# A change to a kernel

A Trainium2 kernel in raw Bass. Each change is traced through the code before it is run; then its result is given, and at the end why.

## The inputs

From the reference program:

~~~python
kernel_name = 'mk_macaron_d1_jaxref_r8_71a774'
~~~

The reference program's inputs, by name, type and shape:

~~~text
L0_attn_x: float32 [2, 2048, 256]
L0_attn_conv_w: float32 [3, 256, 192]
L0_attn_conv_b: float32 [192]
L0_attn_wq: float32 [64, 8, 64]
L0_attn_bq: float32 [8, 64]
L0_attn_wk: float32 [64, 8, 64]
L0_attn_bk: float32 [8, 64]
L0_attn_wv: float32 [64, 8, 64]
L0_attn_bv: float32 [8, 64]
L0_attn_wo: float32 [8, 64, 64]
L0_attn_bo: float32 [64]
L0_attn_proj_w: float32 [64, 256]
L0_attn_proj_b: float32 [256]
L0_ffn_gate_up_proj: float32 [8, 352, 256]
L0_ffn_down_proj: float32 [8, 256, 176]
L0_ffn_router_w: float32 [8, 256]
~~~

## The kernel

This version passes the check below. Parts that the changes do not touch are left out, as marked.

~~~python
from contextlib import ExitStack
import numpy as np
import concourse.bass as bass
from concourse import mybir
ALU = mybir.AluOpType
ACT = mybir.ActivationFunctionType
AX = mybir.AxisListType
F32 = mybir.dt.float32
F32R = mybir.dt.float32r
BF16 = mybir.dt.bfloat16
I32 = mybir.dt.int32
P = 128
BATCH, SEQ, D = 2, 2048, 256
TOKENS = BATCH * SEQ
TILES = TOKENS // P
DC = D // P
E, TOPK = 8, 2
H = 176
GU = 2 * H
HW = H // 2
HC = ((0, HW), (HW, HW))
EW = DC * GU + 2 * D
SLOT_TILES = (TOPK * TOKENS + E * (P - 1)) // P
SLOT_TILES += SLOT_TILES % 2
# ... lines 25 to 30 stand in the diff
GROUPS = TILES // GROUP
BATCHED = 4
EPS = 1e-5
# ... lines 34 to 39 stand in the diff
    def did(self, instruction):
        instruction.then_inc(self.sem, 1)
        self.n += 1
    def wait(self):
        self.eng.wait_ge(self.sem, self.loop + self.n)
    def enter(self, var, per_round):
        self.n0, self.per_round = self.n, per_round
        self.loop = var * per_round
# ... lines 48 to 53 stand in the diff
    with ctx:
        def sb(name, shape, dt=F32):
            return ctx.enter_context(nc.sbuf_tensor(name, shape, dt))
        def pb(name, banks):
            return ctx.enter_context(nc.psum_tensor(name, [P, 512 * banks], F32))
        def sem(name):
            return ctx.enter_context(nc.semaphore(name))
        x_sb = sb("x_sb", [P, TILES * D])
        h_ring = sb("h_ring", [P, GROUP, D])
# ... lines 63 to 75 stand in the diff
        ident_bf = sb("ident_bf", [P, P], BF16)
        before_bf = sb("before_bf", [P, P], BF16)
# ... lines 78 to 84 left out
        zeros = sb("zeros", [P, TILES * E])
        keep = sb("keep", [P, TILES])
        stats = sb("stats", [P, GROUP, 6])
        mv = sb("mv", [P, GROUP, 2])
# ... lines 89 to 106 stand in the diff
        eadj = sb("eadj", [P, E])
        slot = sb("slot", [P, TOPK, TILES])
# ... lines 109 to 152 stand in the diff
        F = pb("F", 1)
        SS = pb("SS", 2)
        G = pb("G", 1)
        loaded = sem("loaded")
        made = sem("made")
# ... lines 158 to 165 stand in the diff
        last = {n: sem(f"last_{n}") for n in "g0 g1 g2 g3 combined gate".split()}
        x_in = [sem(f"x_in{g}") for g in range(GROUPS)]
        R = [dict() for _ in range(2)]
        for L in range(2):
            for n in ("logits", "picked", "diff", "expd", "counted", "tiles", "lanes", "numbered", "tabled", "table", "gate_pool",
                      "staged", "g0", "g1", "g2", "g3", "rowsT", "rowsT_hi", "rowsT_lo", "gu", "silu",
                      "hid", "hidT", "hidT_hi", "hidT_lo",
# ... lines 173 to 186 stand in the diff
        out_rows = out.rearrange("b s d -> (b s) d").rearrange("(i p) d -> p i d", p=P)
        x_view = x_sb[:, :].rearrange("p (i d) -> p i d", d=D)
        w_view = w_lo[:, :].rearrange("p (e n) -> p e n", n=EW)
# ... lines 190 to 204 stand in the diff
            if not isinstance(n, int) or n > 0:
                eng.wait_ge(sem, n)
        FIRST_TURN, LOOP_FROM, LOOP_TO, LAST_TURN = -PRE - 1, 4, TILES - PRE - 1, TILES + POST
        def turns(eng, turn, chain=None, per=0):
            for i in range(FIRST_TURN, LOOP_FROM):
                turn(i, i % 2)
            with eng.Fori(0, (LOOP_TO - LOOP_FROM) // 2) as j:
                if chain:
                    chain.enter(j, per)
                for u in range(2):
                    turn(LOOP_FROM + 2 * j + u, u)
            if chain:
                chain.leave((LOOP_TO - LOOP_FROM) // 2)
            for i in range(LOOP_TO, LAST_TURN):
                turn(i, i % 2)
# ... lines 220 to 227 left out
                step(s, s, 0)
        def is_tile(s):
# ... lines 230 to 235 stand in the diff
        @block.sync
        def _(sp):
# ... lines 238 to 258 left out
            def store_y(L):
# ... lines 260 to 262 left out
                with sp.Fori(0, SLOT_TILES // RING) as j:
                    for u in range(RING):
                        sp.wait_ge(r["y_sb"], RING * j + u + 1 + 2)
                        sp.dma_start(y_dram[bass.ds((RING * j + u) * P, P), :], y_sb[:, u, :]
                                     ).then_inc(r[f"st{u}"], 16)
                for u in range(RING):
# ... lines 269 to 274 stand in the diff
            store_second()
# ... lines 276 to 285 left out
        def _(pool):
            made_n = [0]
            def const_step(ins):
                ins.then_inc(made, 1)
                made_n[0] += 1
                pool.wait_ge(made, made_n[0])
# ... lines 292 to 305 left out
            const_step(pool.memset(keep[:, :], 1.0))
# ... lines 307 to 319 stand in the diff
                    for p in range(2):
                        pool.wait_ge(r["tiles"], 2 * j + p + 1)
                        for k in range(TOPK):
                            ins = pool.tensor_tensor(
# ... lines 324 to 351 left out
                        pool.sem_inc(z["gate"], 1)
# ... lines 353 to 357 left out
            def attention():
                t = T
                def turn(i, u):
# ... lines 361 to 366 left out
                    if there(b):
# ... lines 368 to 370 left out
                        pool.wait_ge(t["stage"], b + 1)
                        pool.sem_inc(t["gate"], 1)
                        for k in range(TOPK):
                            pool.indirect_dma_start(
# ... lines 375 to 381 stand in the diff
            end_phase(pool, 1)
# ... lines 383 to 392 left out
        def _(a):
            def experts(r):
                a.sem_inc(r["rowsT_hi"], 2)
                a.sem_inc(r["hidT_hi"], 2)
                a.sem_inc(r["y_sb"], 2)
# ... lines 398 to 426 left out
            def attention():
                t = T
                def turn(i, u):
# ... lines 430 to 452 stand in the diff
                        after(a, t["logits"], b)
                        a.activation(hT_sb[:, 0, :], A[:, D:2 * D], ACT.Copy).then_inc(t["hrT_sb"], 1)
                    if there(i + 1):
# ... lines 456 to 458 left out
                        for h in range(NH):
                            e = a.activation(pr[:, q, h, :], SS[:, h * P:(h + 1) * P], ACT.Exp,
# ... lines 461 to 467 stand in the diff
                a.preload_act_table(ACT.Copy)
                with a.Fori(0, TILES // 2) as j:
                    for p in range(2):
                        a.wait_ge(first["transposed"], 2 * j + p + 1)
                        a.activation(hT_sb[:, p, :], (A, B)[p][:, 0:D], ACT.Copy).then_inc(first["copied"], 1)
            def difference(r):
                a.wait_ge(r["diff"], 1)
                a.activation(wtmp[:, 0, :], wtmp[:, 1, :], ACT.Exp).then_inc(r["expd"], 1)
# ... lines 476 to 482 stand in the diff
            experts(R[0])
# ... lines 484 to 491 left out
        def _(v):
            st = Steps(v, dve)
# ... lines 494 to 497 left out
            v.wait_ge(const, 3)
            v.tensor_scalar(erank[:, :], iota_f[:, 0:E], -float(E), None, ALU.add).then_inc(const, 1)
            v.tensor_scalar(number[:, :], iota_f[:, 0:TILES], float(P), part_f[:, 0:1], ALU.mult, ALU.add
# ... lines 501 to 519 stand in the diff
                    for u in range(GROUP):
                        st.did(v.bn_stats(stats[:, u, :], x_tile(GROUP * g + u)))
                    st.wait()
                    v.sem_inc(passed_dve, 1)
                    for u in range(GROUP):
                        st.did(v.bn_aggr(mv[:, u, :], stats[:, u, :]))
# ... lines 526 to 532 stand in the diff
                        if g:
                            v.wait_ge(first["transposed"], GROUP * (g - 1) + u + 1)
                        v.tensor_scalar(h_ring[:, u, :], x_tile(GROUP * g + u), mv[:, u, 0:1],
                                        rstd[:, u:u + 1], ALU.subtract, ALU.mult).then_inc(first["normed"], 1)
            def add_experts(z, t, q, rows_in):
                v.wait_ge(z[f"g{q}"], rows_in)
                for k in range(TOPK):
                    st.did(v.scalar_tensor_tensor(out=x_tile(t), in0=yg[:, q, k, :], scalar=wts[:, k, bass.ds(t, 1)],
                                                  in1=x_tile(t), op0=ALU.mult, op1=ALU.add))
                    st.wait()
                v.sem_inc(z["combined"], 1)
            def last_sum():
                v.sem_inc(last["combined"], PAIRS)
# ... lines 546 to 551 left out
            def route(L, from_psum):
# ... lines 553 to 603 left out
                with v.Fori(0, TILES // BATCHED // 2) as j:
                    for p in range(2):
                        v.wait_ge(r["tabled"], 2 * j + p + 1)
                        at = bass.ds((2 * j + p) * BATCHED, BATCHED)
                        for where, onehot, width, done in ((stile, tile_oh, SLOT_TILES, "tiles"),
                                                           (slane, lane_oh, P, "lanes")):
                            for k in range(TOPK):
                                ins = v.tensor_tensor(
# ... lines 612 to 628 left out
                v.sem_inc(r["hid"], 2)
                v.sem_inc(r["rowsT_lo"], 2)
                v.sem_inc(r["hidT_lo"], 2)
# ... lines 632 to 653 left out
            def attention():
                t = T
                def stats_of(b, col):
                    st.did(v.bn_stats(stats[:, col, :], x_tile(b)))
                    st.wait()
                    v.sem_inc(passed_dve, 1)
                    st.did(v.bn_aggr(mv4[:, col, :], stats[:, col, :]))
                def turn(i, u):
                    if there(i):
                        v.wait_ge(t["exp"], i + 1)
# ... lines 664 to 696 stand in the diff
                        st.did(v.tensor_reduce(nmax[:, q, :], SS[:, :].rearrange("p (h s) -> p h s", s=P), AX.X,
# ... lines 698 to 728 stand in the diff
                        v.tensor_copy(lg[:, bass.ds(b, 1), :].rearrange("p a e -> p (a e)"), G[:, P:P + E]
# ... lines 730 to 739 stand in the diff
            route(0, True)
# ... lines 741 to 751 left out
        def _(pe):
            held_regs = [pe.alloc_register(f"weights_held{u}") for u in range(2)]
            next_regs = [pe.alloc_register(f"weights_next{u}") for u in range(RING)]
            def weights_vo():
# ... lines 756 to 762 stand in the diff
                    pe.wait_ge(z["normed"], t + 1)
# ... lines 764 to 768 left out
                def logits(p, t):
# ... lines 770 to 801 left out
            def experts(r):
# ... lines 803 to 865 left out
                with pe.Fori(0, ROUNDS) as j:
                    at = [held(reg) for reg in held_regs + next_regs]
# ... lines 868 to 873 left out
                at = [held(reg) for reg in held_regs + next_regs]
                for u in range(2, 2 + RING):
                    s = RING * ROUNDS + u
# ... lines 877 to 914 stand in the diff
                            x = pe.transpose(CC[:, h * P:(h + 1) * P], pr[:, u, h, :], ident[:, :])
                        x.then_inc(t["prT"], 1)
# ... lines 917 to 923 stand in the diff
                        x.then_inc(t["xT"], 1)
                    if there(i - POST):
                        b, q = i - POST, (u + POST) % 2
# ... lines 927 to 969 stand in the diff
            pe.wait_ge(const, 5)
            first_router()
# ... lines 972 to 978 stand in the diff
            weights_vo()
            pe.wait_ge(const, 6)
# ... lines 981 to 986 left out
def kernel(**inputs):
# ... lines 988 to 990 left out
    from concourse.bass_utils import run_bass_kernel_spmd as _run
# ... lines 992 to 998 stand in the diff
        "wvT": _np.concatenate([a["L0_attn_wv"].transpose(2, 1, 0), a["L0_attn_bv"].T.reshape(KD, NH, 1)], 2),
# ... lines 1000 to 1021 left out
~~~

## The check

Each version is built for the chip and then run in the instruction-level simulator with its race detector on. The run must end, and the outputs must be finite and agree with the reference within bounds. A version can fail by a data race, a semaphore race, a deadlock, NaN or inf, wrong values, a read of memory that it has not written, or a refusal by the build. The simulator fills memory that was never written with NaN and refuses most reads of bytes that still belong to an earlier tile. The race detector takes semaphore waits and drains, with what follows from them, as order. Queue order serves between TensorE's matmuls and transposes, except in the row-tile case below; on another engine it does not order a compute instruction's write after an earlier compute instruction's read, whatever the distance. It also counts as data races, when nothing orders them, two engines on one PSUM bank and 32-partition quadrant, reads included; two matmuls from different row tiles of one tiling mode into one bank and quadrant; and two Pool instructions in which different Q7 cores both read or both write the same 16 partitions, the cores being counted from each operand's start partition. A wait on an engine's compute instruction covers its earlier compute instructions. Most reads of SBUF or PSUM bytes last written under another tensor's name are refused, padding included.

## Change 1, to the kernel above

~~~diff
--- before.py
+++ after.py
@@ -25,6 +25,9 @@
 TAPS, W = 3, 64
 NH, KD = 8, 64
 SCALE = float(KD) ** -0.5
+CW = TAPS * 3 * W + W
+V_AT = TAPS * 2 * W
+V_END = TAPS * 3 * W
 HEAD_AT = [4 * (h % 2) + h // 2 for h in range(NH)]
 PRE, POST = 5, 3
 GROUP = 8
@@ -34,6 +37,12 @@
 MAGIC = 12582912.0
 RSQRT_SEED = float(0x5F3759DF)
 MASKED = -1e9
+class Overlay:
+    def __init__(self, tensor):
+        self.tensor, self.at = tensor, 0
+    def take(self, rows, n, width):
+        first, self.at = self.at, self.at + n * width
+        return self.tensor[0:rows, first:self.at].rearrange("p (n w) -> p n w", w=width)
 class Steps:
     def __init__(self, eng, sem):
         self.eng, self.sem, self.n, self.loop = eng, sem, 0, 0
@@ -48,6 +57,19 @@
     def leave(self, rounds):
         assert self.n == self.n0 + self.per_round, (self.n - self.n0, self.per_round)
         self.n, self.loop = self.n0 + rounds * self.per_round, 0
+NEWTON = 1 + 3 * 4
+def newton(eng, st, va, g, t):
+    st.did(eng.tensor_scalar(g.bitcast(I32), va.bitcast(I32), -0.5, RSQRT_SEED, ALU.mult, ALU.add))
+    st.wait()
+    for _ in range(3):
+        st.did(eng.tensor_tensor(t, g, g, ALU.mult))
+        st.wait()
+        st.did(eng.tensor_tensor(t, t, va, ALU.mult))
+        st.wait()
+        st.did(eng.tensor_scalar(t, t, -0.5, 1.5, ALU.mult, ALU.add))
+        st.wait()
+        st.did(eng.tensor_tensor(g, g, t, ALU.mult))
+        st.wait()
 def macaron_kernel(nc, x, conv_w, conv_b, wq, wk, wvT, wo, bq, bk, bo, proj_w, proj_b, gupT, dpT, rwT,
                    out, h_dram, y_dram):
     ctx = ExitStack()
@@ -63,13 +85,15 @@
         w_lo = sb("w_lo", [P, E * EW])
         w_hi = sb("w_hi", [P, E * EW], F32R)
         rw_sb = sb("rw_sb", [P, DC * E])
-        conv_sb = sb("conv_sb", [P, TAPS * DC, 3 * W])
+        conv_lo = sb("conv_lo", [P, DC, CW], F32R)
+        conv_hi = sb("conv_hi", [P, DC, CW], F32R)
         convb_sb = sb("convb_sb", [P, 2])
-        wq_sb = sb("wq_sb", [W + 1, NH * KD])
-        wk_sb = sb("wk_sb", [W + 1, NH * KD])
+        wqk_lo = sb("wqk_lo", [W + 1, 2, NH * KD], F32R)
+        wqk_hi = sb("wqk_hi", [W + 1, 2, NH * KD], F32R)
         wvT_sb = sb("wvT_sb", [KD, NH, W + 1])
         wo_sb = sb("wo_sb", [KD, NH, W])
-        vo_sb = sb("vo_sb", [W + 1, NH * W])
+        wvo_hi = sb("wvo_hi", [W + 1, NH * W], F32R)
+        wvo_lo = sb("wvo_lo", [W + 1, NH * W], F32R)
         bo_sb = sb("bo_sb", [W, 1])
         proj_sb = sb("proj_sb", [W + 1, D])
         ident = sb("ident", [P, P])
@@ -89,18 +113,21 @@
         var = sb("var", [P, GROUP])
         rstd = sb("rstd", [P, GROUP])
         nt = sb("nt", [P, GROUP])
+        shared = sb("shared", [P, 2752])
+        shared_r = sb("shared_r", [P, 2048], F32R)
         hT_sb = sb("hT_sb", [P, 2, D])
         lg = sb("lg", [P, TILES, E])
-        lg2 = sb("lg2", [P, TILES, E])
-        tmp = sb("tmp", [P, TILES, E])
+        in_routing = Overlay(shared)
+        lg2 = in_routing.take(P, TILES, E)
+        tmp = in_routing.take(P, TILES, E)
         top = sb("top", [P, TOPK, TILES])
         pick = sb("pick", [P, TOPK, TILES])
         oh = sb("oh", [P, TOPK, TILES, E])
         sel_bf = sb("sel_bf", [P, TILES * E], BF16)
         wts = sb("wts", [P, TOPK, TILES])
         wtmp = sb("wtmp", [P, 2, TILES])
-        tot = sb("tot", [P, E, TILES])
-        cum = sb("cum", [P, E, TILES])
+        tot = in_routing.take(P, E, TILES)
+        cum = in_routing.take(P, E, TILES)
         ecnt = sb("ecnt", [P, E])
         etil = sb("etil", [P, E])
         etcum = sb("etcum", [P, E])
@@ -109,44 +136,54 @@
         stile = sb("stile", [P, TOPK, TILES])
         slane = sb("slane", [P, TOPK, TILES])
         slot_i = sb("slot_i", [P, TOPK, TILES], I32)
-        eidw = sb("eidw", [1, SLOT_TILES, E])
+        eidw = in_routing.take(1, SLOT_TILES, E)
         eidf = sb("eidf", [1, SLOT_TILES])
         at_i = sb("at_i", [1, SLOT_TILES + 2], I32)
         pr = sb("pr", [P, 2, NH, P])
         number = sb("number", [P, TILES])
         lane_oh = pr[:, :, :, :].rearrange("p b (k n) s -> p b k n s", k=TOPK)
-        tile_oh = h_ring[:, :, :].rearrange("p i d -> p (i d)")[:, 0:2 * TOPK * BATCHED * SLOT_TILES].rearrange(
-            "p (b k n s) -> p b k n s", b=2, k=TOPK, n=BATCHED)
+        tile_oh = in_routing.take(P, 2 * TOPK * BATCHED, SLOT_TILES).rearrange("p (b k n) s -> p b k n s", b=2, k=TOPK)
         tok_i = sb("tok_i", [P, SLOT_TILES], I32)
         RING = 4
         PAIRS = 4
         stage = sb("stage", [P, 2, RING], I32)
-        rows = sb("rows", [P, RING, D])
-        rowsT_hi = sb("rowsT_hi", [P, 2, D], F32R)
-        rowsT_lo = sb("rowsT_lo", [P, 2, D], F32R)
-        gate = sb("gate", [P, 2, H])
-        hid = sb("hid", [P, 2, H])
-        hidT_hi = sb("hidT_hi", [HW, 2, 2 * P], F32R)
-        hidT_lo = sb("hidT_lo", [HW, 2, 2 * P], F32R)
-        y_sb = sb("y_sb", [P, RING, D])
+        in_experts, in_experts_r = Overlay(shared), Overlay(shared_r)
+        rows = in_experts.take(P, RING, D)
+        rowsT_hi = in_experts_r.take(P, 2, D)
+        rowsT_lo = in_experts_r.take(P, 2, D)
+        gate = in_experts.take(P, 2, H)
+        hid = in_experts.take(P, 2, H)
+        hidT_hi = in_experts_r.take(HW, 2, 2 * P)
+        hidT_lo = in_experts_r.take(HW, 2, 2 * P)
+        y_sb = in_experts.take(P, RING, D)
         cstage = sb("cstage", [P, PAIRS, TOPK], I32)
         yg = sb("yg", [P, PAIRS, TOPK, D])
-        xT = sb("xT", [P, 2, DC, P + TAPS - 1])
-        qT = sb("qT", [W + 1, P])
-        kT = sb("kT", [W + 1, P])
-        vT = sb("vT", [W + 1, P])
-        qh = sb("qh", [P, 512])
-        kh = sb("kh", [P, 512])
-        vo = sb("vo", [P, 2, 512])
+        in_attention, in_attention_r = Overlay(shared), Overlay(shared_r)
+        qh_hi = in_attention_r.take(P, 1, 512)[:, 0, :]
+        qh_lo = in_attention_r.take(P, 1, 512)[:, 0, :]
+        kh_hi = in_attention_r.take(P, 1, 512)[:, 0, :]
+        kh_lo = in_attention_r.take(P, 1, 512)[:, 0, :]
+        vo = in_attention.take(P, 2, 512)
+        prT = in_attention.take(P, NH, P)
+        ha = in_attention.take(P, 2, D)
+        xT_hi = sb("xT_hi", [P, 2, DC, P + TAPS - 1], F32R)
+        xT_lo = sb("xT_lo", [P, 2, DC, P + TAPS - 1], F32R)
+        vtap = sb("vtap", [W, P])
+        qkv = sb("qkv", [W, 3, P])
+        qkv_hi = sb("qkv_hi", [W + 1, 3, P], F32R)
+        qkv_lo = sb("qkv_lo", [W + 1, 3, P], F32R)
         nmax = sb("nmax", [P, 2, NH])
         psums = sb("psums", [P, 2, NH])
         prec = sb("prec", [P, 2, NH])
-        prT = sb("prT", [P, NH, P])
-        mha = sb("mha", [P, W])
         mhaT = sb("mhaT", [W + 1, P])
-        ha = sb("ha", [P, 2, D])
         hr = sb("hr", [P, 2, D])
         mv4 = sb("mv4", [P, 4, 2])
+        var4 = sb("var4", [P, 4])
+        nt4 = sb("nt4", [P, 4])
+        rstd4 = sb("rstd4", [P, 4])
+        shift4 = sb("shift4", [P, 4])
+        conv_in = yg[:, :, :, :].rearrange("p n k d -> p (n k d)")[:, 0:DC * V_END].rearrange("p (c n) -> p c n", c=DC)
+        wqk_in = h_ring[0:W + 1, :, :].rearrange("p i d -> p (i d)")[:, 0:2 * NH * KD].rearrange("p (a n) -> p a n", a=2)
         A = pb("A", 1)
         B = pb("B", 1)
         CC = pb("CC", 2)
@@ -158,8 +195,9 @@
         const = sem("const")
         phase = sem("phase")
         dve = sem("dve")
-        act = sem("act")
+        pool_steps = sem("pool_steps")
         wprep = sem("wprep")
+        late = sem("late")
         high = sem("high")
         low = sem("low")
         first = {n: sem(f"first_{n}") for n in "normed transposed copied stored".split()}
@@ -173,14 +211,15 @@
                       "y", "y_sb", "st0", "st1", "st2", "st3"):
                 R[L][n] = sem(f"r{L}_{n}")
         T = {n: sem(f"a_{n}") for n in (
-            "g0", "g1", "gate", "stage", "combined", "normed", "xT", "hrT", "xT_sb", "hrT_sb", "halo", "qk", "v",
-            "qkv_sb", "qh", "kh", "vh", "qh_sb", "kh_sb", "vo_sb", "scores", "max", "exp", "rec", "norm", "prT",
-            "prT_a", "prT_d", "mha", "mha_sb", "mhaT", "mhaT_sb", "out", "logits", "res", "lg", "routed", "stored0", "stored1")}
+            "g0", "g1", "gate", "stage", "combined", "moments", "rstd", "normed", "xT", "hrT", "xT_hi", "xT_lo",
+            "hrT_sb", "halo", "conv", "qkv", "qkv_hi", "qkv_lo", "qh", "kh", "vh", "qh_hi", "kh_hi", "heads", "vo",
+            "scores", "max", "exp", "rec", "norm", "prT", "prT_even", "prT_odd", "mha", "mhaT", "out", "logits", "res",
+            "lg", "routed", "stored0", "stored1")}
         written = sem("written")
         rw_in = sem("rw_in")
         final = sem("final")
         passed_dve = sem("passed_dve")
-        passed_pe = sem("passed_pe")
+        passed_pool = sem("passed_pool")
         ENGINES = 5
         block = ctx.enter_context(nc.Block())
         x_rows = x.rearrange("b s d -> (b s) d").rearrange("(i p) d -> p i d", p=P)
@@ -190,15 +229,20 @@
         loads = [(w_view[:, :, 0:DC * GU], gupT)]
         loads += [(w_view[0:HW, :, DC * GU + c * D:DC * GU + (c + 1) * D], dpT[o:o + w, :, :])
                   for c, (o, w) in enumerate(HC)]
-        loads += [(conv_sb[:, :, :], conv_w), (convb_sb[:, 0:1], conv_b[0:2 * W, :]),
-                  (convb_sb[0:W, 1:2], conv_b[2 * W:3 * W, :]), (wq_sb[0:W, :], wq), (wq_sb[W:W + 1, :], bq),
-                  (wk_sb[0:W, :], wk), (wk_sb[W:W + 1, :], bk), (wvT_sb[:, :, :], wvT),
+        loads += [(conv_in, conv_w), (convb_sb[:, 0:1], conv_b[0:2 * W, :]),
+                  (convb_sb[W:2 * W, 1:2], conv_b[2 * W:3 * W, :]), (wvT_sb[:, :, :], wvT),
                   (wo_sb[:, :, :], wo), (bo_sb[:, :], bo), (proj_sb[0:W, :], proj_w), (proj_sb[W:W + 1, :], proj_b)]
-        N_CONST = 10 + BATCH + 4
+        late_loads = [(wqk_in[0:W, 0, :], wq), (wqk_in[W:W + 1, 0, :], bq), (wqk_in[0:W, 1, :], wk),
+                      (wqk_in[W:W + 1, 1, :], bk)]
+        N_CONST = 10 + BATCH + 4 + 1 + 2 * DC
         def weight_parts():
             for e in range(E):
                 for rows_of, cols in ((P, slice(e * EW, e * EW + DC * GU)), (HW, slice(e * EW + DC * GU, (e + 1) * EW))):
-                    yield w_lo[0:rows_of, cols], w_hi[0:rows_of, cols]
+                    yield w_lo[0:rows_of, cols], w_hi[0:rows_of, cols], w_lo[0:rows_of, cols].bitcast(F32R)
+            for c in range(DC):
+                yield conv_in[:, c, :], conv_hi[:, c, 0:V_END], conv_lo[:, c, 0:V_END]
+            for n in range(2):
+                yield wqk_in[:, n, :], wqk_hi[:, n, :], wqk_lo[:, n, :]
         def x_tile(t):
             return x_sb[:, bass.ds(t * D, D)]
         def after(eng, sem, n):
@@ -230,6 +274,8 @@
             return not isinstance(s, int) or 0 <= s < SLOT_TILES
         def there(b):
             return not isinstance(b, int) or 0 <= b < TILES
+        def upto(n):
+            return min(n, TILES) if isinstance(n, int) else n
         def end_phase(eng, k):
             eng.drain().then_inc(phase, 1)
             eng.wait_ge(phase, ENGINES * (k + 1))
@@ -269,6 +315,8 @@
                     sp.wait_ge(r[f"st{u}"], 16 * (SLOT_TILES // RING + 1))
             store_first()
             end_phase(sp, 0)
+            for dst, src in late_loads:
+                sp.dma_start(dst, src).then_inc(late, 16)
             end_phase(sp, 1)
             store_y(0)
             end_phase(sp, 2)
@@ -307,13 +355,19 @@
             for b in range(1, BATCH + 1):
                 edge = b * TILES // BATCH - 1
                 const_step(pool.memset(keep[:, edge:edge + 1], 0.0))
-            for t in (qT, kT, vT, mhaT):
-                const_step(pool.memset(t[W:W + 1, :], 1.0))
+            const_step(pool.memset(mhaT[W:W + 1, :], 1.0))
+            const_step(pool.memset(qkv[:, :, :], 1.0))
+            const_step(pool.tensor_copy(qkv_hi[W:W + 1, :, :], qkv[0:1, :, :]))
+            const_step(pool.memset(qkv[:, :, :], 0.0))
+            const_step(pool.tensor_copy(qkv_lo[W:W + 1, :, :], qkv[0:1, :, :]))
+            for c in range(DC):
+                for part in (conv_hi, conv_lo):
+                    const_step(pool.tensor_copy(part[:, c, V_END:], zeros[:, 0:W]))
             assert made_n[0] == N_CONST
             def low_parts():
-                for n, (whole, hi) in enumerate(weight_parts()):
+                for n, (whole, hi, lo) in enumerate(weight_parts()):
                     pool.wait_ge(high, n + 1)
-                    pool.tensor_tensor(whole.bitcast(F32R), whole, hi.bitcast(F32), ALU.subtract).then_inc(low, 1)
+                    pool.tensor_tensor(lo, whole, hi.bitcast(F32), ALU.subtract).then_inc(low, 1)
             def numbers(L):
                 r = R[L]
                 with pool.Fori(0, TILES // BATCHED // 2) as j:
@@ -375,7 +429,21 @@
                                 out=yg[:, q, k, :], out_offset=None, in_=y_dram[:, :],
                                 in_offset=bass.IndirectOffsetOnAxis(ap=cstage[:, q, k:k + 1], axis=0)
                             ).then_inc(t[f"g{q}"], 16)
-                turns(pool, turn)
+                    if u == 1:
+                        pool.wait_ge(t["moments"], i - FIRST_TURN + 1)
+                        after(pool, t["normed"], upto(i + 4))
+                        after(pool, t["routed"], upto(i - 2))
+                        pool.sem_inc(passed_pool, 1)
+                        steps.did(pool.tensor_scalar(var4[:, :], mv4[:, :, 1], EPS, None, ALU.add))
+                        steps.wait()
+                        newton(pool, steps, var4[:, :], rstd4[:, :], nt4[:, :])
+                        steps.did(pool.tensor_tensor(shift4[:, :], mv4[:, :, 0], rstd4[:, :], ALU.mult))
+                        steps.wait()
+                        steps.did(pool.tensor_scalar(shift4[:, :], shift4[:, :], -1.0, None, ALU.mult))
+                        steps.wait()
+                        pool.sem_inc(t["rstd"], 2)
+                steps = Steps(pool, pool_steps)
+                turns(pool, turn, steps, 3 + NEWTON)
             end_phase(pool, 0)
             low_parts()
             numbers(0)
@@ -430,23 +498,45 @@
                     if there(i + 1):
                         b, q = i + 1, (u + 1) % 2
                         a.wait_ge(t["qh"], b + 1)
-                        a.activation(qh[:, :], CC[:, 0:512], ACT.Copy, scale=SCALE).then_inc(t["qh_sb"], 1)
+                        a.activation(qh_hi, CC[:, 0:512], ACT.Copy, scale=SCALE).then_inc(t["qh_hi"], 1)
+                        a.wait_ge(t["kh"], b + 1)
+                        a.activation(kh_hi, CC[:, 512:1024], ACT.Copy).then_inc(t["kh_hi"], 1)
                         a.wait_ge(t["vh"], b + 1)
-                        a.activation(vo[:, q, :], F[:, :], ACT.Copy).then_inc(t["vo_sb"], 1)
+                        a.activation(vo[:, q, :], F[:, :], ACT.Copy).then_inc(t["vo"], 1)
+                    if u == 0 and (there(i + 4) or there(i - POST) or there(i - POST + 1)):
+                        a.wait_ge(t["rstd"], i - FIRST_TURN)
+                        for b, dst, done, col in ((i + 3, ha, t["normed"], 0), (i - POST, hr, t["routed"], 2)):
+                            for k in range(2):
+                                if not there(b + k):
+                                    continue
+                                if col == 0:
+                                    after(a, t["xT"], b + k - 1)
+                                    place = 1 - k
+                                else:
+                                    after(a, t["hrT"], b + k - 1)
+                                    after(a, t[f"stored{k}"], 8 * (b - 1 if k == 0 else b + 1))
+                                    place = k
+                                a.activation(dst[:, place, :], x_tile(b + k), ACT.Identity,
+                                             bias=shift4[:, col + k:col + k + 1],
+                                             scale=rstd4[:, col + k:col + k + 1]).then_inc(done, 1)
+                    if there(i + 2):
+                        a.wait_ge(t["qkv"], i + 3)
+                        a.activation(qkv_hi[0:W, :, :], qkv[:, :, :], ACT.Copy).then_inc(t["qkv_hi"], 1)
                     if there(i):
                         a.wait_ge(t["prT"], i + 1)
-                        a.activation(prT[:, 0:4, :], CC[:, 0:512].rearrange("p (h n) -> p h n", h=4),
-                                     ACT.Copy).then_inc(t["prT_a"], 1)
+                        for half, done in enumerate(("prT_even", "prT_odd")):
+                            a.activation(prT[:, 4 * half:4 * half + 4, :],
+                                         CC[:, 512 * half:512 * (half + 1)].rearrange("p (h n) -> p h n", h=4),
+                                         ACT.Copy).then_inc(t[done], 1)
                     if there(i + 3):
                         b, q = i + 3, (u + 3) % 2
                         a.wait_ge(t["xT"], b + 1)
                         if there(i - POST):
                             a.wait_ge(t["hrT"], i - POST + 1)
-                        after(a, t["qk"], b - 1)
-                        after(a, t["v"], b - 1)
+                        after(a, t["conv"], b - 1)
                         after(a, t["halo"], b - 1)
-                        a.activation(xT[:, q, :, TAPS - 1:], A[:, 0:D].rearrange("p (c n) -> p c n", c=DC),
-                                     ACT.Copy).then_inc(t["xT_sb"], 1)
+                        a.activation(xT_hi[:, q, :, TAPS - 1:], A[:, 0:D].rearrange("p (c n) -> p c n", c=DC),
+                                     ACT.Copy).then_inc(t["xT_hi"], 1)
                     if there(i - POST):
                         b = i - POST
                         a.wait_ge(t["hrT"], b + 1)
@@ -461,7 +551,7 @@
                                              bias=nmax[:, q, h:h + 1], accum_out=psums[:, q, h:h + 1])
                         e.then_inc(t["exp"], 1)
                 a.wait_ge(wprep, 1)
-                a.activation(vo_sb[:, :], A[0:W + 1, :], ACT.Copy).then_inc(wprep, 1)
+                a.activation(wvo_hi[:, :], A[0:W + 1, :], ACT.Copy).then_inc(wprep, 1)
                 a.preload_act_table(ACT.Exp)
                 turns(a, turn)
             def first_copies():
@@ -476,7 +566,9 @@
             a.sem_inc(first["copied"], 2)
             first_copies()
             end_phase(a, 0)
-            for whole, hi in weight_parts():
+            for n, (whole, hi, _) in enumerate(weight_parts()):
+                if n == 2 * E + DC:
+                    a.wait_ge(late, 16 * len(late_loads))
                 a.activation(hi, whole, ACT.Copy).then_inc(high, 1)
             difference(R[0])
             end_phase(a, 1)
@@ -501,19 +593,6 @@
                             ).then_inc(const, 1)
             v.wait_ge(const, 5)
             v.memset(at_i[:, :], 0)
-            def newton(cols):
-                va, g, t = var[:, 0:cols], rstd[:, 0:cols], nt[:, 0:cols]
-                st.did(v.tensor_scalar(t.bitcast(I32), va.bitcast(I32), 1, None, ALU.logical_shift_right))
-                st.wait()
-                st.did(v.tensor_scalar(g.bitcast(I32), t.bitcast(I32), -1.0, RSQRT_SEED, ALU.mult, ALU.add))
-                st.wait()
-                for _ in range(3):
-                    st.did(v.tensor_tensor(t, g, g, ALU.mult))
-                    st.wait()
-                    st.did(v.scalar_tensor_tensor(out=t, in0=t, scalar=-0.5, in1=va, op0=ALU.mult, op1=ALU.mult))
-                    st.wait()
-                    st.did(v.scalar_tensor_tensor(out=g, in0=t, scalar=1.5, in1=g, op0=ALU.add, op1=ALU.mult))
-                    st.wait()
             def first_norm():
                 for g in range(GROUPS):
                     v.wait_ge(x_in[g], 16)
@@ -526,7 +605,7 @@
                     st.wait()
                     st.did(v.tensor_scalar(var[:, :], mv[:, :, 1], EPS, None, ALU.add))
                     st.wait()
-                    newton(GROUP)
+                    newton(v, st, var[:, :], rstd[:, :], nt[:, :])
                     if g:
                         v.wait_ge(first["stored"], 16 * g)
                     for u in range(GROUP):
@@ -664,33 +743,37 @@
                         v.reciprocal(prec[:, u, :], psums[:, u, :]).then_inc(t["rec"], 1)
                     if there(i + 2):
                         b, q = i + 2, u
-                        v.wait_ge(t["xT_sb"], b + 1)
-                        after(v, t["qk"], b)
-                        after(v, t["v"], b)
-                        v.tensor_scalar(xT[:, 1 - q, :, 0:TAPS - 1], xT[:, q, :, P:P + TAPS - 1],
-                                        keep[:, bass.ds(b, 1)], None, ALU.mult).then_inc(t["halo"], 1)
+                        v.wait_ge(t["xT_lo"], b + 1)
+                        after(v, t["conv"], b)
+                        for part in (xT_hi, xT_lo):
+                            halo = v.tensor_scalar(part[:, 1 - q, :, 0:TAPS - 1], part[:, q, :, P:P + TAPS - 1].bitcast(F32),
+                                                   keep[:, bass.ds(b, 1)], None, ALU.mult)
+                        halo.then_inc(t["halo"], 1)
                     if there(i + 1):
-                        v.wait_ge(t["kh"], i + 2)
-                        v.tensor_copy(kh[:, :], CC[:, 512:1024]).then_inc(t["kh_sb"], 1)
-                    if u == 0 and (there(i + 4) or there(i - POST) or there(i - POST + 1)):
+                        v.wait_ge(t["qh_hi"], i + 2)
+                        v.scalar_tensor_tensor(out=qh_lo, in0=CC[:, 0:512], scalar=SCALE, in1=qh_hi.bitcast(F32),
+                                               op0=ALU.mult, op1=ALU.subtract)
+                        v.wait_ge(t["kh_hi"], i + 2)
+                        v.tensor_tensor(kh_lo, CC[:, 512:1024], kh_hi.bitcast(F32), ALU.subtract
+                                        ).then_inc(t["heads"], 1)
+                    if there(i + PRE):
+                        b, q = i + PRE, (u + PRE) % 2
+                        add_experts(t, b, q, 8 * TOPK * (b - q + 2))
+                        if u == 0:
+                            after(v, t["rstd"], i - FIRST_TURN)
+                            v.sem_inc(passed_dve, 1)
+                        stats_of(b, u)
+                    if there(i + 2):
+                        v.wait_ge(t["conv"], i + 3)
+                        after(v, t["qkv_hi"], i + 2)
+                        v.tensor_scalar(qkv[:, 0, :], B[0:W, 0:P], convb_sb[0:W, 0:1], None, ALU.add)
+                        v.tensor_scalar(qkv[:, 1, :], B[W:2 * W, 0:P], convb_sb[W:2 * W, 0:1], None, ALU.add)
+                        st.did(v.tensor_scalar(vtap[:, :], B[W:2 * W, P + 1:2 * P + 1], convb_sb[W:2 * W, 1:2], None,
+                                               ALU.add))
                         st.wait()
-                        st.did(v.tensor_scalar(var[:, 0:4], mv4[:, :, 1], EPS, None, ALU.add))
+                        st.did(v.tensor_tensor(qkv[:, 2, :], B[0:W, P:2 * P], vtap[:, :], ALU.add))
                         st.wait()
-                        newton(4)
-                        for b, dst, done, col in ((i + 3, ha, t["normed"], 0), (i - POST, hr, t["routed"], 2)):
-                            for k in range(2):
-                                if not there(b + k):
-                                    continue
-                                if col == 0:
-                                    after(v, t["xT"], b + k - 1)
-                                    place = 1 - k
-                                else:
-                                    after(v, t["hrT"], b + k - 1)
-                                    after(v, t[f"stored{k}"], 8 * (b - 1 if k == 0 else b + 1))
-                                    place = k
-                                v.tensor_scalar(dst[:, place, :], x_tile(b + k), mv4[:, col + k, 0:1],
-                                                rstd[:, col + k:col + k + 1], ALU.subtract, ALU.mult
-                                                ).then_inc(done, 1)
+                        v.sem_inc(t["qkv"], 1)
                     if there(i + 1):
                         q = (u + 1) % 2
                         v.wait_ge(t["scores"], i + 2)
@@ -698,31 +781,30 @@
                                                ALU.max))
                         st.wait()
                         v.tensor_scalar(nmax[:, q, :], nmax[:, q, :], -1.0, None, ALU.mult).then_inc(t["max"], 1)
-                    if there(i):
-                        v.wait_ge(t["prT"], i + 1)
-                        v.tensor_copy(prT[:, 4:8, :], CC[:, 512:1024].rearrange("p (h n) -> p h n", h=4)
-                                      ).then_inc(t["prT_d"], 1)
-                    if there(i - 1):
-                        v.wait_ge(t["mhaT"], i)
-                        v.tensor_scalar(mhaT[0:W, :], G[0:W, 0:P], bo_sb[:, 0:1], None, ALU.add
-                                        ).then_inc(t["mhaT_sb"], 1)
-                    if there(i + PRE):
-                        b, q = i + PRE, (u + PRE) % 2
-                        add_experts(t, b, q, 8 * TOPK * (b - q + 2))
-                        stats_of(b, u)
                     if there(i + 2):
-                        v.wait_ge(t["v"], i + 3)
-                        v.tensor_scalar(qT[0:W, :], B[0:W, 0:P], convb_sb[0:W, 0:1], None, ALU.add)
-                        v.tensor_scalar(kT[0:W, :], B[W:2 * W, 0:P], convb_sb[W:2 * W, 0:1], None, ALU.add)
-                        v.tensor_scalar(vT[0:W, :], B[0:W, P:2 * P], convb_sb[0:W, 1:2], None, ALU.add
-                                        ).then_inc(t["qkv_sb"], 1)
+                        v.wait_ge(t["qkv_hi"], i + 3)
+                        v.tensor_tensor(qkv_lo[0:W, :, :], qkv[:, :, :], qkv_hi[0:W, :, :].bitcast(F32), ALU.subtract
+                                        ).then_inc(t["qkv_lo"], 1)
+                    if there(i + 3):
+                        b, q = i + 3, (u + 3) % 2
+                        v.wait_ge(t["xT_hi"], b + 1)
+                        v.tensor_tensor(xT_lo[:, q, :, TAPS - 1:], A[:, 0:D].rearrange("p (c n) -> p c n", c=DC),
+                                        xT_hi[:, q, :, TAPS - 1:].bitcast(F32), ALU.subtract).then_inc(t["xT_lo"], 1)
                     if there(i - 1):
                         b = i - 1
                         v.wait_ge(t["out"], b + 1)
+                        if there(i - POST):
+                            v.wait_ge(t["logits"], i - POST + 1)
                         st.did(v.tensor_tensor(x_tile(b), x_tile(b), G[:, D:2 * D], ALU.add))
                         st.wait()
                         v.sem_inc(t["res"], 1)
+                        if u == 0:
+                            after(v, t["rstd"], i - FIRST_TURN)
+                            v.sem_inc(passed_dve, 1)
                         stats_of(b, 2 + u)
+                    if u == 1:
+                        st.wait()
+                        v.sem_inc(t["moments"], 2)
                     if there(i - POST):
                         b = i - POST
                         v.wait_ge(t["logits"], b + 1)
@@ -730,10 +812,17 @@
                                       ).then_inc(t["lg"], 1)
                     if there(i):
                         v.wait_ge(t["mha"], i + 1)
-                        v.tensor_copy(mha[:, :], F[:, 0:W]).then_inc(t["mha_sb"], 1)
+                        v.tensor_scalar(mhaT[0:W, :], F[0:W, 0:P], bo_sb[:, 0:1], None, ALU.add
+                                        ).then_inc(t["mhaT"], 1)
+                v.wait_ge(wprep, 2)
+                v.tensor_tensor(wvo_lo[:, :], A[0:W + 1, :], wvo_hi[:, :].bitcast(F32), ALU.subtract).then_inc(wprep, 1)
                 st.did(v.memset(mv4[:, :, :], 1.0))
-                v.memset(xT[:, 0, :, 0:TAPS - 1], 0.0).then_inc(const, 1)
-                turns(v, turn, st, 12 + 2 * (1 + TOPK + 2 + 3))
+                for part in (xT_hi, xT_lo):
+                    lead = v.tensor_scalar(part[:, 0, :, 0:TAPS - 1],
+                                           zeros[:, 0:DC * (TAPS - 1)].rearrange("p (c n) -> p c n", c=DC),
+                                           1.0, None, ALU.mult)
+                lead.then_inc(const, 1)
+                turns(v, turn, st, 2 * (TOPK + 2 + 2 + 1 + 3))
             first_norm()
             end_phase(v, 0)
             v.wait_ge(loaded, 16 * len(loads))
@@ -756,7 +845,7 @@
                 for h in range(NH):
                     i = pe.matmul(A[0:W + 1, h * W:(h + 1) * W], wvT_sb[:, h, :], wo_sb[:, h, :], start=True, stop=True)
                 i.then_inc(wprep, 1)
-                pe.wait_ge(wprep, 2)
+                pe.wait_ge(wprep, 3)
             def first_router():
                 z = first
                 def turn(u, t):
@@ -877,38 +966,59 @@
                     step(s, s, 0, at[u], at[u - 2])
             def attention():
                 t = T
+                def split(dst, stationary, moving, start, stop, **kw):
+                    for n, (s, m) in enumerate(((0, 0), (0, 1), (1, 0))):
+                        x = pe.matmul(dst, stationary[s], moving[m], start=start and n == 0, stop=stop and n == 2, **kw)
+                    return x
                 def turn(i, u):
                     if there(i + 1):
                         b, q = i + 1, (u + 1) % 2
-                        pe.wait_ge(t["qkv_sb"], b + 1)
-                        after(pe, t["prT_a"], i)
-                        after(pe, t["prT_d"], i)
-                        for o, wgt, src, done in ((0, wq_sb, qT, "qh"), (512, wk_sb, kT, "kh")):
+                        pe.wait_ge(t["qkv_lo"], b + 1)
+                        after(pe, t["prT_odd"], i)
+                        for n, done in enumerate(("qh", "kh")):
                             for m in range(4):
-                                x = pe.matmul(CC[:, o + m * P:o + (m + 1) * P], wgt[:, m * P:(m + 1) * P], src[:, :],
-                                              start=True, stop=True)
+                                cols = slice(m * P, (m + 1) * P)
+                                x = split(CC[:, 512 * n + m * P:512 * n + (m + 1) * P],
+                                          (wqk_hi[:, n, cols], wqk_lo[:, n, cols]),
+                                          (qkv_hi[:, n, :], qkv_lo[:, n, :]), True, True)
                             x.then_inc(t[done], 1)
-                        after(pe, t["mha_sb"], i)
-                        after(pe, t["vo_sb"], b)
-                        pe.matmul(F[:, :], vT[:, :], vo_sb[:, :], start=True, stop=True).then_inc(t["vh"], 1)
-                        pe.wait_ge(t["qh_sb"], b + 1)
-                        pe.wait_ge(t["kh_sb"], b + 1)
+                        after(pe, t["mhaT"], i)
+                        after(pe, t["vo"], b)
+                        split(F[:, :], (qkv_hi[:, 2, :], qkv_lo[:, 2, :]), (wvo_hi[:, :], wvo_lo[:, :]), True, True
+                              ).then_inc(t["vh"], 1)
+                    if there(i + 2):
+                        b, q = i + 2, u
+                        pe.wait_ge(t["xT_lo"], b + 1)
+                        after(pe, t["halo"], b)
+                        after(pe, t["qkv"], b)
+                        for c in range(DC):
+                            for k in range(TAPS):
+                                split(B[:, 0:P], (conv_hi[:, c, k * P:(k + 1) * P],
+                                                  conv_lo[:, c, k * P:(k + 1) * P]),
+                                      (xT_hi[:, q, c, k:k + P], xT_lo[:, q, c, k:k + P]),
+                                      c == 0 and k == 0, c == DC - 1 and k == TAPS - 1)
+                        for c in range(DC):
+                            split(B[:, P:2 * P + TAPS - 1], (conv_hi[:, c, V_AT:V_AT + P],
+                                                             conv_lo[:, c, V_AT:V_AT + P]),
+                                  (xT_hi[:, q, c, :], xT_lo[:, q, c, :]), c == 0, False, skip_group_check=True)
+                        for c in range(DC):
+                            x = split(B[:, P:2 * P], (conv_hi[:, c, V_AT + P:], conv_lo[:, c, V_AT + P:]),
+                                      (xT_hi[:, q, c, TAPS - 1:], xT_lo[:, q, c, TAPS - 1:]), False, c == DC - 1,
+                                      skip_group_check=True)
+                        x.then_inc(t["conv"], 1)
+                    if there(i + 1):
+                        b = i + 1
+                        pe.wait_ge(t["heads"], b + 1)
                         after(pe, t["exp"], b)
                         for m in range(2):
                             pe.matmul(SS[:, 512 * m:512 * (m + 1)], ident_bf[:, :], mask_bf[:, :], start=True,
                                       stop=False, skip_group_check=True)
                         for h in range(NH):
                             lo, at, m = KD * (h % 2), HEAD_AT[h], h // 2
-                            x = pe.matmul(SS[:, at * P:(at + 1) * P], qh[lo:lo + KD, m * P:(m + 1) * P],
-                                          kh[lo:lo + KD, m * P:(m + 1) * P], start=False, stop=(m == 3),
-                                          skip_group_check=True)
+                            part = (slice(lo, lo + KD), slice(m * P, (m + 1) * P))
+                            x = split(SS[:, at * P:(at + 1) * P], (qh_hi[part], qh_lo[part]), (kh_hi[part], kh_lo[part]),
+                                      False, m == 3, skip_group_check=True)
                         x.then_inc(t["scores"], 1)
-                    if there(i - 1):
-                        pe.wait_ge(t["mha_sb"], i)
-                        after(pe, t["res"], i - 1)
-                        after(pe, t["lg"], i - POST)
-                        pe.sem_inc(passed_pe, 1)
-                        pe.transpose(G[0:W, 0:P], mha[:, :], ident[:, :]).then_inc(t["mhaT"], 1)
                     if there(i):
                         pe.wait_ge(t["norm"], i + 1)
                         for h in range(NH):
@@ -917,7 +1027,7 @@
                     if there(i + 3):
                         b, q = i + 3, (u + 1) % 2
                         pe.wait_ge(t["normed"], b + 1)
-                        after(pe, t["xT_sb"], b)
+                        after(pe, t["xT_lo"], b)
                         after(pe, t["hrT_sb"], i - POST)
                         for c in range(DC):
                             x = pe.transpose(A[:, c * P:(c + 1) * P], ha[:, q, c * P:(c + 1) * P], ident[:, :])
@@ -927,43 +1037,29 @@
                         pe.wait_ge(t["routed"], b + 1)
                         after(pe, t["hrT_sb"], b)
                         if not there(i + 3):
-                            pe.wait_ge(t["xT_sb"], TILES)
+                            pe.wait_ge(t["xT_lo"], TILES)
                         for c in range(DC):
                             x = pe.transpose(A[:, D + c * P:D + (c + 1) * P], hr[:, u, c * P:(c + 1) * P],
                                              ident[:, :])
                         x.then_inc(t["hrT"], 1)
-                    if there(i + 2):
-                        b, q = i + 2, u
-                        pe.wait_ge(t["xT_sb"], b + 1)
-                        after(pe, t["halo"], b)
-                        after(pe, t["qkv_sb"], b)
-                        for o, w, dst, done in ((0, 2 * W, B[:, 0:P], "qk"), (2 * W, W, B[0:W, P:2 * P], "v")):
-                            for c in range(DC):
-                                for k in range(TAPS):
-                                    x = pe.matmul(dst, conv_sb[:, k * DC + c, o:o + w], xT[:, q, c, k:k + P],
-                                                  start=(c == 0 and k == 0), stop=(c == DC - 1 and k == TAPS - 1))
-                            x.then_inc(t[done], 1)
+                    after(pe, t["res"], upto(i - 1))
+                    after(pe, t["lg"], i - POST)
                     if there(i - 1):
-                        pe.wait_ge(t["mhaT_sb"], i)
+                        pe.wait_ge(t["mhaT"], i)
+                        pe.matmul(G[:, D:2 * D], mhaT[:, :], proj_sb[:, :], start=True, stop=True
+                                  ).then_inc(t["out"], 1)
                     if there(i - POST):
-                        if not there(i - 1):
-                            pe.wait_ge(t["res"], TILES)
                         pe.wait_ge(t["hrT_sb"], i - POST + 1)
-                        after(pe, t["lg"], i - POST)
                         for c in range(DC):
                             x = pe.matmul(G[:, P:P + E], hT_sb[:, 0, c * P:(c + 1) * P], rw_sb[:, c * E:(c + 1) * E],
                                           start=(c == 0), stop=(c == DC - 1))
                         x.then_inc(t["logits"], 1)
-                    if there(i - 1):
-                        pe.matmul(G[:, D:2 * D], mhaT[:, :], proj_sb[:, :], start=True, stop=True
-                                  ).then_inc(t["out"], 1)
                     if there(i):
-                        pe.wait_ge(t["prT_a"], i + 1)
-                        pe.wait_ge(t["prT_d"], i + 1)
-                        pe.wait_ge(t["vo_sb"], i + 2 if there(i + 1) else i + 1)
-                        for h in range(NH):
-                            x = pe.matmul(F[:, 0:W], prT[:, HEAD_AT[h], :], vo[:, u, h * W:(h + 1) * W],
-                                          start=(h == 0), stop=(h == NH - 1))
+                        pe.wait_ge(t["vo"], i + 2 if there(i + 1) else i + 1)
+                        for n, h in enumerate(list(range(0, NH, 2)) + list(range(1, NH, 2))):
+                            pe.wait_ge(t["prT_even" if n < 4 else "prT_odd"], i + 1)
+                            x = pe.matmul(F[0:W, 0:P], vo[:, u, h * W:(h + 1) * W], prT[:, HEAD_AT[h], :],
+                                          start=(n == 0), stop=(n == NH - 1))
                         x.then_inc(t["mha"], 1)
                 turns(pe, turn)
             pe.wait_ge(rw_in, 16)
@@ -972,7 +1068,7 @@
             pe.wait_ge(loaded, 16 * len(loads))
             end_phase(pe, 0)
             route(0)
-            pe.wait_ge(low, 2 * E)
+            pe.wait_ge(low, 2 * E + DC + 2)
             end_phase(pe, 1)
             experts(R[0])
             end_phase(pe, 2)
@@ -992,7 +1088,8 @@
     a = {n: _np.asarray(v) for n, v in inputs.items()}
     f32 = {
         "x": a["L0_attn_x"],
-        "conv_w": a["L0_attn_conv_w"].reshape(TAPS, DC, P, 3 * W).transpose(2, 0, 1, 3).reshape(P, TAPS * DC, 3 * W),
+        "conv_w": _np.concatenate([part.reshape(TAPS, DC, P, -1).transpose(2, 1, 0, 3).reshape(P, DC, -1) for part in
+                                   (a["L0_attn_conv_w"][:, :, 0:2 * W], a["L0_attn_conv_w"][:, :, 2 * W:])], 2),
         "conv_b": a["L0_attn_conv_b"].reshape(3 * W, 1),
         "wq": a["L0_attn_wq"].reshape(W, NH * KD),
         "wk": a["L0_attn_wk"].reshape(W, NH * KD),
~~~

### Trace

1. The diff in order.
 - Constants `CW` = 640, `V_AT` = 384, `V_END` = 576; class `Overlay`; a shared `newton` for DVE and Pool.
 - SBUF: conv, q/k and vo weights split into hi/lo F32R. Routing, experts and attention buffers become views of `shared` [P, 2752] and `shared_r` [P, 2048]. `tile_oh` leaves `h_ring`; `conv_in` lies in `yg`, `wqk_in` in `h_ring`.
 - Semaphores: `pool_steps`, `late`, `passed_pool`, and new names in `T`.
 - Loads: q/k weights become `late_loads`; `N_CONST` and `weight_parts` grow.
 - Pool: new memsets and copies; Newton on `var4`/`rstd4` inside attention.
 - ACT: qh_hi, kh_hi, the normalisation, qkv_hi, both prT halves, xT_hi.
 - DVE: all lo parts, qkv, moments, mhaT, wvo_lo.
 - PE: three-product `split`, conv in bank B, F holding the transposed mha, A transposes waiting on `xT_lo`.
 - Host: `conv_w` rearranged.

2. Overlay widths. `SLOT_TILES` = (8192 + 1016) // 128 = 71, made 72. Routing: 4 × 256 + 72 × 8 + 16 × 72 = 1024 + 576 + 1152 = 2752. Experts: 1024 + 352 + 352 + 1024 = 2752, and in `shared_r` 4 × 512 = 2048. Attention: 1024 + 1024 + 512 = 2560, and 2048. Every view fits, and each is one tensor name, so a change of use is not a foreign-name read.

3. Staged weights. `conv_in` needs 2 × 576 = 1152 of `yg`'s 2048 columns. PE waits `loaded` before `end_phase(pe, 0)`, and ACT reads the parts after `end_phase(a, 0)`, which waits for all five engines. ACT waits `late` at n = 2·8 + 2 = 18, the first q/k part. `high` and `low` reach 16 + 2 + 2 = 20, and PE waits `2 * E + DC + 2` = 20. `wqk_in` is loaded after SP's phase 0, when the first normalisation has finished with `h_ring`. This closes.

4. Constants. Former: four ones memsets. Now: one for mhaT, four for qkv and its copies, and 2·DC = 4 zero columns. `10 + BATCH + 4 + 1 + 2 * DC` adds 1 + 4 to the former count, which agrees.

5. Convolution numbers. The host row per chunk is 3 × 128 q/k columns, then 3 × 64 v columns. `V_AT:V_AT+P` = 384:512 is v taps 0 and 1; `V_AT+P:` = 512:640 is tap 2 and zeros. Output B[:, 128:258] gives tap 0 on partitions 0–63 and tap 1 on 64–127; DVE reads tap 1 one column later, `P + 1:2 * P + 1`. Tap 2 accumulates onto B[:, 128:256] before DVE adds the halves. The second `start` clears the bank's bits only after q/k has finished, and the Trainium skill's PSUM page says that clears bits, not data. The values are right.

6. Step counts. DVE per turn: TOPK 2, stats 2 + 2, the residual add 1, vtap and v sum 2, max 1 = 10, so 20 per round; the code passes 2 × (2 + 2 + 2 + 1 + 3) = 20. Pool per round: 1 + 13 + 2 = 16 = `3 + NEWTON`. Both `leave` assertions hold.

7. wprep: PE increments to 1, ACT waits 1 and makes 2, DVE waits 2 and makes 3, PE waits 3. ACT and DVE read A in turn there. Closed.

8. Bank CC. ACT reads CC[:, 0:512] for qh_hi; DVE reads the same bank after `v.wait_ge(t["qh_hi"], i + 2)`. ACT's next CC read is CC[:, 512:1024], another bank, and DVE waits `kh_hi` before that one. ACT's next reads are of prT, which PE writes after norm, hence after scores and `heads`. No two engines meet here.

9. Bank A now has two readers. Question: can DVE's new `xT_lo` read meet an ACT read of A? In turn i ACT runs
 `a.activation(xT_hi[:, q, :, TAPS - 1:], A[:, 0:D]...).then_inc(t["xT_hi"], 1)`, and then, for b = i − POST, `a.wait_ge(t["hrT"], b + 1)`, `after(a, t["logits"], b)` and `a.activation(hT_sb[:, 0, :], A[:, D:2 * D], ACT.Copy).then_inc(t["hrT_sb"], 1)`.
 DVE runs `v.wait_ge(t["xT_hi"], b + 1)` with b = i + 3, then `v.tensor_tensor(xT_lo..., A[:, 0:D]..., ALU.subtract)`.
 A is one bank: 512 fp32 columns, both halves on all 128 partitions. The column ranges differ but the bank and quadrants do not.

10. Run turn i = 10. ACT, before xT_hi of block 13, has already waited `hrT` ≥ 8. After it, the wait for hrT ≥ 8 (b = 7) passes at once. `after(a, t["logits"], 7)` asks for seven logits, blocks 0 to 6, the last issued in turn 9. ACT then starts the hT copy from A. DVE passes `xT_hi` ≥ 14 as soon as block 13's xT_hi completes and starts its subtract from A. Both are released by the same point and neither waits for the other.

11. Could something else order them? Copy before subtract: DVE would need `hrT_sb` ≥ 8 or something after it. The first such is logits of block 7, and DVE waits `v.wait_ge(t["logits"], i - POST + 1)` only in the residual section, after the `xT_lo` subtract. The `qkv_hi` wait before it covers an earlier ACT instruction. A wait on xT_hi covers ACT's earlier work, not the later hT copy.
 Subtract before copy: ACT would need `xT_lo` ≥ 14. PE's `after(pe, t["xT_lo"], b)` with b = 13 asks only for 13, the previous block; PE's `xT_lo` wait for block 13 as b + 1 comes in turn 11. The required seven logits come from turn 9. `if not there(i + 3): pe.wait_ge(t["xT_lo"], TILES)` applies only at i ≥ 29. So no edge exists in either direction.

12. Extent. The pair occurs whenever both `there(i + 3)` and `there(i - POST)` hold: i = 3 to 28. At i = 3, `after(a, t["logits"], 0)` is no wait at all. Before the change ACT alone read A in these lines, with PE held by `xT_sb` and `hrT_sb`; the change put a second reader on the bank. The Trainium skill's PSUM page states that ScalarE and VectorE reads on one bank and quadrant collide, disjoint columns included.

13. Remaining places, briefly. PE's later writes to A wait `xT_lo` and `hrT_sb`, so writes are ordered. In G, PE waits `res` and `lg` before writing, and DVE waits `logits` before reading the residual. In F, `mhaT` and `vo` guard the next writer. `rstd` waits pair with `moments` by turn parity, and no cycle shows. Pool touches no PSUM.

14. Weighing. Sizes, counts, layouts and weight staging agree. The one fault is the unordered ACT copy and DVE subtract on bank A, in 26 turns of the attention phase, with no wait in either direction. The forecast is a data race reported as a PSUM bank conflict.

Verdict before the run: it fails with a data race (chance of passing: 5 in 100).

### Result

The version failed with a data race.

~~~text
PsumBankConflict: PSUM bank conflict (core 0): DVE READ(A) and the earlier Activation READ(A) both use PSUM bank 0, partitions 0-31, and nothing orders them: the earlier instruction is Activation instruction #419 and engine DVE is only synchronized with Activation instructions through #418.
Prior Instruction I-1595 : ACT Activation wait:S[a_hrT]>=1 out=[dt.float32@hT_sb_set:[[512, 128], [1, 256]]] in=[dt.float32@A_set+256:[[512, 128], [1, 256]], 0, 1, 0] func=ActivationFunctionType.Copy  update:S[a_hrT_sb]++1
Current Instruction I-2836 : DVE TensorTensor wait:S[a_xT_hi]>=7 out=[dt.float32r@xT_lo_set+2:[[520, 128], [130, 2], [1, 128]]] in=[dt.float32@A_set:[[512, 128], [1, 256]], dt.float32@xT_hi_set+2:[[520, 128], [130, 2], [1, 128]]] op=AluOpType.subtract  update:S[a_xT_lo]++1
~~~

## Trying a fix

Steps 9 to 12 found this. Activation I-1595 (#419, `a_hrT` >= 1) is turn 3's copy for block 0. DVE I-2836 (`a_xT_hi` >= 7) is block 6's subtract, synchronised only through #418. Activation must wait for `xT_lo` of block `i + 3`.

~~~diff
--- before.py
+++ after.py
@@ -542,4 +542,6 @@
                         a.wait_ge(t["hrT"], b + 1)
                         after(a, t["logits"], b)
+                        if there(i + 3):
+                            a.wait_ge(t["xT_lo"], i + 4)
                         a.activation(hT_sb[:, 0, :], A[:, D:2 * D], ACT.Copy).then_inc(t["hrT_sb"], 1)
                     if there(i + 1):
~~~

Block `i + 3` raises `xT_lo` to `i + 4`, so the copy follows the subtract; the next subtract follows the copy through the next `xT_hi`. From turn 29, PE's wait for `xT_lo` at `TILES` orders the pair. In the printed lines, DVE's waits before the subtract need only earlier Activation work, so no cycle appears. The risk is a later fault that this one hid, in Pool's Newton steps or the numerical bounds. Chance of passing: 82 in 100.

The patched version passed the check.

The run confirms that the `xT_lo` wait removes the conflict, and that no later fault in Pool's Newton steps or the bounds fails this check; the patched version was not run on a chip. The patch cures the fault: the copy follows the subtract, and both stay. It gives up the freedom to start the copy before DVE reaches `xT_lo` in its turn. A DVE wait for `hrT_sb` at `i - POST + 1` before the subtract, where block `i - POST` exists, would by the printed lines order the pair the other way.

## Why change 1 failed

The deciding rule is bank × quadrant, whatever the columns; the Trainium skill's PSUM page gives it and the checker applies it. The copy into `hT_sb` also stands in the earlier passing kernel. There the printed lines give ACT alone reads of `A`, and the rule is about two engines. A chip would be exposed too: that page measured ScalarE-read with VectorE-read raising `PSUM_COLLISION` and returning wrong data when the accesses overlap.

The trace in hindsight. Steps 9 to 11 decided it and hold, and step 12 named i = 3 as the first turn, which is the turn that the message shows. One phrase in step 1 is too wide: "DVE: all lo parts" leaves out Pool's `low_parts`, which makes `conv_lo` and `wqk_lo`; the verdict does not rest on it. Step 8 closes rightly, but its "hence" is wrong: PE's `norm` wait is for block `i`, while the `heads` in question are of block `i + 1`. It is PE's queue that puts the `prT` transposes after the scores, which wait for those `heads`. The failing run stopped at this pair, so it tested the `A`, `F` and `G` orders closed in step 13 at most up to turn 3. The patched version ran to the end and passed, which agrees with that step.

To carry over. When a change gives an engine a new access to a PSUM bank, list the other engines' accesses to that bank and quadrant, reads and disjoint columns included, and look for waits that order each against the new one, in either direction. A wait on one instruction does not cover those that stand later in its engine's queue.
